# A change to a kernel

A Trainium2 kernel in raw Bass. Each change is traced through the code before it is run; then its result is given, and at the end why.

## The inputs

From the reference program:

~~~python
kernel_name = 'mk_dlrm_tower_d1_rec_r8_702ea5'
~~~

The reference program's inputs, by name, type and shape:

~~~text
r_dense_x: float32 [2048, 128]
ids: int32 [2048, 26]
tbl_0: float32 [1250, 128]
tbl_1: float32 [12500, 128]
tbl_2: float32 [1250, 128]
tbl_3: float32 [125000, 128]
tbl_4: float32 [1250, 128]
tbl_5: float32 [1250, 128]
tbl_6: float32 [1000, 128]
tbl_7: float32 [1000, 128]
tbl_8: float32 [12500, 128]
tbl_9: float32 [1000, 128]
tbl_10: float32 [1000, 128]
tbl_11: float32 [1000, 128]
tbl_12: float32 [1000, 128]
tbl_13: float32 [1250, 128]
tbl_14: float32 [12500, 128]
tbl_15: float32 [1000, 128]
tbl_16: float32 [1000, 128]
tbl_17: float32 [12500, 128]
tbl_18: float32 [12500, 128]
tbl_19: float32 [1000, 128]
tbl_20: float32 [12500, 128]
tbl_21: float32 [1250, 128]
tbl_22: float32 [1000, 128]
tbl_23: float32 [1250, 128]
tbl_24: float32 [1250, 128]
tbl_25: float32 [12500, 128]
W_top1: float32 [479, 512]
b_top1: float32 [512]
W_top2: float32 [512, 256]
b_top2: float32 [256]
W_top3: float32 [256, 1]
~~~

## The kernel

This version passes the check below. Lines that stand in the diff are not repeated here, as marked.

~~~python
from contextlib import ExitStack
import concourse.bass as bass
from concourse import mybir
F32 = mybir.dt.float32
F32R = mybir.dt.float32r
I32 = mybir.dt.int32
ALU = mybir.AluOpType
ACT = mybir.ActivationFunctionType
B, D, F = 2048, 128, 26
NF = F + 1
H1, H2 = 512, 256
P = 128
SLOT = 32
TILE = P
PAIR = 2 * TILE
STEPS = B // PAIR
S4 = P // SLOT
GROUPS = TILE // S4
JB = 7
JS = S4 * JB
GW = 256
SETG = 4
SETS = GROUPS // SETG
N1, N2 = H1 // P, H2 // P
OH_FIELDS = (6, 7, 9, 10, 11, 12, 15)
OH_ROWS = 1000
KT = 8
# ... lines 28 to 36 stand in the diff
OS = NG + 1
# ... lines 38 to 44 stand in the diff
        sb = lambda name, shape, dt=F32: ctx.enter_context(nc.sbuf_tensor(name, shape, dt))
# ... lines 46 to 52 stand in the diff
        w3_sb = sb("w3_sb", [P, N2])
        b1_sb = sb("b1_sb", [P, N1])
# ... lines 55 to 91 stand in the diff
        quad_transposed = sem("quad_transposed")
        quad_h = sem("quad_h")
        quad_l = sem("quad_l")
        x_kept = sem("x_kept")
# ... lines 96 to 102 stand in the diff
        h1_h = sem("h1_h")
        h1_l = sem("h1_l")
        w2_done = sem("w2_done")
        h2_made = sem("h2_made")
        w3_done = sem("w3_done")
        y_made = sem("y_made")
        y_turned = sem("y_turned")
        y_out = sem("y_out")
        block = ctx.enter_context(nc.Block())
        f32 = lambda ap: ap.bitcast(F32)
# ... lines 113 to 123 stand in the diff
            for a in range(2):
                ks = slice(KH * a, KH * (a + 1))
                chunks.append((rows_of[:, ks, :], OH_P, tab[0:OH_P, n, 0, ks, :], tab[0:OH_P, n, 1, ks, :]))
        TAB_CHUNKS = len(chunks)
        for jj in range(JB + 1):
            src = w1_pairs[:, jj, :] if jj < JB else w1_dense
            chunks.append((src, P, w1_sb[:, 0, jj, :], w1_sb[:, 1, jj, :]))
# ... lines 131 to 153 stand in the diff
                    for k in range(QUADS):
                        if not first:
                            pool.wait_ge(quad_transposed, 2 * QUADS * t - 2 * QUADS + QUADS * u + k + 1)
                            pool.sem_inc(room_seen, 1)
                        for v in quad_slots[k]:
                            if v < NG:
                                f = GATHERED[v]
                                pool.indirect_dma_start(
                                    out=rows[u][:, v, :], out_offset=None, in_=gathered[v],
                                    in_offset=bass.IndirectOffsetOnAxis(ap=idx[u][:, f:f + 1], axis=0),
                                ).then_inc(rows_in[u][k], 16)
            gather(0, True)
            with pool.Fori(1, STEPS) as t:
                gather(t, False)
        @block.sync
        def _(sp):
            def load(t, u, first):
                if not first:
                    sp.wait_ge(rows_in[u][QUADS - 1], ROWS_IN[-1] * t)
                sp.dma_start(idx[u][:], ids_t[2 * t + u]).then_inc(idx_in[u], 16)
                if not first:
                    sp.wait_ge(quad_transposed, 2 * QUADS * t - QUADS * (1 - u))
# ... lines 176 to 191 stand in the diff
                    load_ids(t + 1, False)
                spread(t, 0, first)
                if not last:
# ... lines 195 to 206 stand in the diff
            step(STEPS - 1, False, True)
            sp.wait_ge(y_made, STEPS + 1)
            sp.dma_start(out.rearrange("(t p) o -> t (p o)", p=TILE), y_rows[:]).then_inc(y_out, 16)
# ... lines 210 to 390 stand in the diff
                    pe.wait_ge(quad_l, 2 * QUADS * t + m - 1)
                pe.wait_ge(rows_in[u][k], ROWS_IN[k] * t + ROWS_IN[k])
                if XS in quad_slots[k]:
                    pe.wait_ge(x_in[u], 16 * t + 16)
# ... lines 395 to 436 stand in the diff
                    for n in range(N2):
# ... lines 438 to 471 stand in the diff
def kernel(**inputs):
    import numpy as np
    import concourse.bacc as bacc
    from concourse.bass_utils import run_bass_kernel_spmd
    arrays = {name: np.ascontiguousarray(a) for name, a in inputs.items()}
    arrays["ids_oh"] = np.ascontiguousarray(arrays["ids"][:, list(OH_FIELDS)].T)
    w1 = arrays.pop("W_top1")
    pairs = NF * (NF - 1) // 2
    row = np.zeros((NF, NF), np.int64)
    a, b = np.triu_indices(NF, k=1)
    row[a, b] = row[b, a] = np.arange(pairs)
    i, j = np.nonzero(~np.eye(NF, dtype=bool))
    vec = np.array(SLOT_OF)
    laid = np.zeros((S4, SLOT, JB, H1), w1.dtype)
    laid[j // JB, i, j % JB] = w1[row[vec[i], vec[j]]]
    arrays["w1_pairs"] = laid.reshape(P, JB, H1)
    arrays["w1_dense"] = np.ascontiguousarray(w1[pairs:])
    arrays["w2"] = np.ascontiguousarray(arrays.pop("W_top2").reshape(N1, P, H2).transpose(1, 0, 2))
    arrays["w3"] = np.ascontiguousarray(arrays.pop("W_top3").reshape(N2, P).T)
    arrays["b1"] = np.ascontiguousarray(arrays.pop("b_top1").reshape(N1, P).T)
    arrays["b2"] = np.ascontiguousarray(arrays.pop("b_top2").reshape(N2, P).T)
    nc = bacc.Bacc("TRN2", target_bir_lowering=False, num_devices=1)
    ap = {name: nc.dram_tensor(name, a.shape, mybir.dt.from_np(a.dtype), kind="ExternalInput").ap()
          for name, a in arrays.items()}
    out = nc.dram_tensor("y", (B, 1), F32, kind="ExternalOutput").ap()
    tower_kernel(nc, ap["r_dense_x"], ap["ids"], ap["ids_oh"], [ap[f"tbl_{f}"] for f in GATHERED],
                 [ap[f"tbl_{f}"] for f in OH_FIELDS], ap["w1_pairs"], ap["w1_dense"],
                 ap["w2"], ap["w3"], ap["b1"], ap["b2"], out)
    return run_bass_kernel_spmd(nc, [arrays], core_ids=[0]).results[0]["y"]
~~~

## The check

Each version is built for the chip and then run in the instruction-level simulator with its race detector on. The run must end, and the outputs must be finite and agree with the reference within bounds. A version can fail by a data race, a semaphore race, a deadlock, NaN or inf, wrong values, a read of memory that it has not written, or a refusal by the build. The simulator fills memory that was never written with NaN and refuses most reads of bytes that still belong to an earlier tile. The race detector takes semaphore waits and drains, with what follows from them, as order. Queue order serves between TensorE's matmuls and transposes, except in the row-tile case below; on another engine it does not order a compute instruction's write after an earlier compute instruction's read, whatever the distance. It also counts as data races, when nothing orders them, two engines on one PSUM bank and 32-partition quadrant, reads included; two matmuls from different row tiles of one tiling mode into one bank and quadrant; and two Pool instructions in which different Q7 cores both read or both write the same 16 partitions, the cores being counted from each operand's start partition. A wait on an engine's compute instruction covers its earlier compute instructions. Most reads of SBUF or PSUM bytes last written under another tensor's name are refused, padding included.

## Change 1, to the kernel above

~~~diff
--- before.py
+++ after.py
@@ -28,9 +28,13 @@
 OH_P = OH_ROWS // KT
 KH = KT // 2
 NOH = len(OH_FIELDS)
-HALVES = 2 * NOH
 ITEMS = [list(range(i, min(NOH, i + 2))) for i in range(0, NOH, 2)]
 NI = len(ITEMS)
+FILLS = [(i, k, 4 // len(tb)) for i, tb in enumerate(ITEMS) for k in range(0, KT, 4 // len(tb))]
+NFILL = len(FILLS)
+EARLY = 2
+EARLY_T = ITEMS[EARLY - 1][-1] + 1
+FIRST_LATE = next(h for h, f in enumerate(FILLS) if f[0] == EARLY)
 GATHERED = tuple(f for f in range(F) if f not in OH_FIELDS)
 NG = len(GATHERED)
 XS = NG
@@ -38,7 +42,12 @@
 SLOT_OF = GATHERED + (F,) + OH_FIELDS
 QF = 4
 QUADS = (NG + 1) // QF
-assert QUADS * QF == NG + 1 and NI % 2 == 0
+assert QUADS * QF == NG + 1 and NI - EARLY == 2 and NFILL % 2 == 0 and FIRST_LATE == SETS
+LATE = [("fill", FIRST_LATE), ("fill", FIRST_LATE + 1)]
+for _k in range(QUADS):
+    LATE += [("quad", _k)] + ([("fill", FIRST_LATE + 2 + _k)] if FIRST_LATE + 2 + _k < NFILL else [])
+AHEAD = [("fill", h) for h in range(FIRST_LATE)]
+L1_FROM = 2
 def tower_kernel(nc, x, ids, ids_oh, gathered, oh_tables, w1_pairs, w1_dense, w2, w3, b1, b2, out):
     ctx = ExitStack()
     with ctx:
@@ -46,7 +55,8 @@
         ps = lambda name, shape: ctx.enter_context(nc.psum_tensor(name, shape, F32))
         sem = lambda name: ctx.enter_context(nc.semaphore(name))
         ident = sb("ident", [P, P])
-        row_of = sb("row_of", [P, KT], I32)
+        first_row_i = sb("first_row_i", [P, 1], I32)
+        first_row = sb("first_row", [P, 1])
         tab = sb("tab", [P, NOH, 2, KT, D], F32R)
         w1_sb = sb("w1_sb", [P, 2, JB + 1, H1], F32R)
         w2_sb = sb("w2_sb", [P, 2, N1, H2], F32R)
@@ -55,37 +65,41 @@
         b2_sb = sb("b2_sb", [P, N2])
         idx = [sb(f"idx{u}", [P, F], I32) for u in range(2)]
         rows = [sb(f"rows{u}", [P, NG + 1, D]) for u in range(2)]
-        ids_b = sb("ids_b", [P, NOH, PAIR], I32)
-        onehot = [sb(f"onehot{r}", [P, KH, PAIR], F32R) for r in range(2)]
+        ids_b = sb("ids_b", [P, NOH, PAIR])
+        onehot = [sb(f"onehot{r}", [P, 4 * PAIR], F32R) for r in range(2)]
         emb = sb("emb", [P, GROUPS, 2, S4, SLOT], F32R)
-        emb_oh = sb("emb_oh", [P, NOH, TILE])
+        held = [sb("held0", [P, EARLY_T, TILE]),
+                sb("held1", [P, NOH, TILE])]
+        x_held = sb("x_held", [P, 2, S4, GROUPS], F32R)
         xz = sb("xz", [P, 2, 2, S4, GROUPS], F32R)
         gram = [sb(f"gram{u}", [P, JS, GROUPS]) for u in range(2)]
-        zh = sb("zh", [P, 2 * S4, JB, GROUPS], F32R)
-        zl = sb("zl", [P, 2 * S4, JB, GROUPS], F32R)
+        zh = sb("zh", [P, 2, S4, JB, GROUPS], F32R)
+        zl = sb("zl", [P, 2, S4, JB, GROUPS], F32R)
         h1 = sb("h1", [P, N1, PAIR])
         h1h = sb("h1h", [P, N1, PAIR], F32R)
         h1l = sb("h1l", [P, N1, PAIR], F32R)
-        h2 = sb("h2", [P, N2, PAIR])
+        h2 = h1[:, 0:N2, :]
         y_sb = sb("y_sb", [P, 2 * STEPS])
         y_rows = sb("y_rows", [2 * STEPS, TILE])
+        turn = [nc.dram_tensor(f"turn{u}", (S4, SLOT, S4, JB * GROUPS), F32).ap() for u in range(2)]
         ps_t = [ps(f"ps_t{i}", [P, QF, TILE]) for i in range(2)]
         ps_g = [ps(f"ps_g{i}", [P, SETG, GW]) for i in range(2)]
         ps_m = [ps(f"ps_m{i}", [P, 2, PAIR]) for i in range(2)]
         consts_made = sem("consts_made")
         small_in = sem("small_in")
-        chunk_in = [sem(f"chunk_in{r}") for r in range(4)]
+        chunk_in = [sem(f"chunk_in{r}") for r in range(3)]
         chunk_h = sem("chunk_h")
         chunk_l = sem("chunk_l")
         pads_zeroed = sem("pads_zeroed")
         room_seen = sem("room_seen")
         idx_in = [sem(f"idx_in{u}") for u in range(2)]
         ids_in = sem("ids_in")
+        ids_less = sem("ids_less")
         x_in = [sem(f"x_in{u}") for u in range(2)]
         rows_in = [[sem(f"rows_in{u}_{k}") for k in range(QUADS)] for u in range(2)]
         onehot_made = sem("onehot_made")
         onehot_used = sem("onehot_used")
-        item_h = sem("item_h")
+        item_out = sem("item_out")
         item_l = sem("item_l")
         held_h = sem("held_h")
         held_l = sem("held_l")
@@ -96,7 +110,8 @@
         set_done = sem("set_done")
         set_h = sem("set_h")
         set_moved = sem("set_moved")
-        gram_spread = [sem(f"gram_spread{u}") for u in range(2)]
+        gram_out = [sem(f"gram_out{u}") for u in range(2)]
+        z_in = [sem(f"z_in{u}") for u in range(2)]
         z_h = sem("z_h")
         z_l = sem("z_l")
         w1_done = sem("w1_done")
@@ -113,11 +128,9 @@
         x_t = x.rearrange("(t p) d -> t p d", p=TILE)
         ids_t = ids.rearrange("(t p) f -> t p f", p=TILE)
         quad_slots = [range(k * QF, (k + 1) * QF) for k in range(QUADS)]
-        SPREADS = 16 * S4 * S4
         ROWS_IN = [16 * sum(v < NG for v in quad_slots[k]) for k in range(QUADS)]
-        ORDER = [w for k in range(max(NI, QUADS)) for w in
-                 ([("item", k)] if k < NI else []) + ([("quad", k)] if k < QUADS else [])]
-        item_fills = [2 * ITEMS[i][-1] + 2 for i in range(NI)]
+        fills_to = [max(h for h, f in enumerate(FILLS) if f[0] == i) + 1 for i in range(NI)]
+        ends_item = {n - 1: i for i, n in enumerate(fills_to)}
         chunks = []
         for n in range(NOH):
             rows_of = oh_tables[n].rearrange("(p k) d -> p k d", k=KT)
@@ -131,23 +144,26 @@
         for a in range(2):
             cs = slice(a * N1 // 2, (a + 1) * N1 // 2)
             chunks.append((w2[:, cs, :], P, w2_sb[:, 0, cs, :], w2_sb[:, 1, cs, :]))
-        flat = [t[:].rearrange("p a b -> p (a b)") for t in (h1, gram[0], gram[1])]
-        stages = [flat[0][:, 0:512], flat[0][:, 512:1024], flat[1][:, 0:512], flat[2][:, 0:512]]
+        STAGES = [t[:].rearrange("p a b -> p (a b)")[:, 0:512] for t in (h1, gram[0], gram[1])]
+        NS = len(STAGES)
         def staged(c):
-            src, parts, hi, _ = chunks[c]
-            at = stages[c % 4][0:parts, :]
+            _, parts, hi, _ = chunks[c]
+            at = STAGES[c % NS][0:parts, :]
             return at if len(hi.shape) == 2 else at.rearrange("p (a b) -> p a b", a=hi.shape[1])
-        def by_vector(part, slots):
-            return emb[:, :, part, :, slots.start:slots.stop].rearrange("p g s f -> p f g s")
+        def by_vector(part, a, b):
+            return emb[:, :, part, :, a:b].rearrange("p g s f -> p f g s")
         def grouped(ap):
             return ap.rearrange("p f (g s) -> p f g s", s=S4)
+        def columns(h):
+            _, _, kb = FILLS[h]
+            return onehot[h % 2][0:OH_P, :].rearrange("p (k n b) -> p k n b", k=kb, b=PAIR)
         @block.gpsimd
         def _(pool):
             nc.gpsimd.memset(ident[:], 0.0).then_inc(consts_made, 1)
             pool.wait_ge(consts_made, 1)
             nc.gpsimd.affine_select(out=ident[:], in_=ident[:], compare_op=ALU.not_equal, fill=1.0, base=0,
                                     pattern=[[-1, P]], channel_multiplier=1).then_inc(consts_made, 1)
-            nc.gpsimd.iota(row_of[:], pattern=[[1, KT]], base=0, channel_multiplier=KT).then_inc(consts_made, 1)
+            nc.gpsimd.iota(first_row_i[:], pattern=[[1, 1]], base=0, channel_multiplier=-KT).then_inc(consts_made, 1)
             def gather(t, first):
                 for u in range(2):
                     pool.wait_ge(idx_in[u], 16 * t + 16)
@@ -176,16 +192,20 @@
                 sp.dma_start(rows[u][:, XS, :], x_t[2 * t + u]).then_inc(x_in[u], 16)
             def load_ids(t, first):
                 if not first:
-                    sp.wait_ge(onehot_made, HALVES * t)
-                sp.dma_start(ids_b[:], ids_oh[:, bass.ts(t, PAIR)].partition_broadcast(P)).then_inc(ids_in, 16)
+                    sp.wait_ge(onehot_made, NFILL * t)
+                sp.dma_start(ids_b[:].bitcast(I32), ids_oh[:, bass.ts(t, PAIR)].partition_broadcast(P)
+                             ).then_inc(ids_in, 16)
             def spread(t, u, first):
+                sp.wait_ge(set_moved, 2 * SETS * t + SETS * (u + 1))
+                for s in range(S4):
+                    sp.dma_start(turn[u][:, :, s, :].rearrange("q i c -> i q c"),
+                                 gram[u][SLOT * s:SLOT * (s + 1), :, :].rearrange("i (q j) g -> i q (j g)", q=S4)
+                                 ).then_inc(gram_out[u], 16)
                 if not first and u == 0:
                     sp.wait_ge(w1_done, 2 * t)
-                sp.wait_ge(set_moved, 2 * SETS * t + SETS * (u + 1))
-                for s in range(S4):
-                    for q in range(S4):
-                        sp.dma_start(f32(zl[SLOT * q:SLOT * (q + 1), S4 * u + s, :, :]),
-                                     gram[u][SLOT * s:SLOT * (s + 1), JB * q:JB * (q + 1), :]).then_inc(gram_spread[u], 16)
+                sp.wait_ge(gram_out[u], 16 * S4 * t + 16 * S4)
+                sp.dma_start(f32(zl[:, u]).rearrange("p s j g -> p (s j g)"),
+                             turn[u].rearrange("q i s c -> (q i) (s c)")).then_inc(z_in[u], 16)
             def step(t, first, last):
                 if not last:
                     load(t + 1, 0, False)
@@ -195,12 +215,13 @@
                     load(t + 1, 1, False)
                 spread(t, 1, first)
             load(0, 0, True)
-            load(0, 1, True)
             load_ids(0, True)
             for c, (src, _, _, _) in enumerate(chunks):
-                if c >= 4:
-                    sp.wait_ge(chunk_l, c - 3)
-                sp.dma_start(staged(c), src).then_inc(chunk_in[c % 4], 16)
+                if c >= NS:
+                    sp.wait_ge(chunk_l, c - NS + 1)
+                sp.dma_start(staged(c), src).then_inc(chunk_in[c % NS], 16)
+                if c == NS:
+                    load(0, 1, True)
             step(0, True, False)
             with sp.Fori(1, STEPS - 1) as t:
                 step(t, False, False)
@@ -210,181 +231,257 @@
             sp.wait_ge(y_out, 16)
         @block.scalar
         def _(act):
-            for dst, src in ((b1_sb, b1), (b2_sb, b2), (w3_sb, w3)):
-                act.dma_start(dst[:], src).then_inc(small_in, 16)
-            for c, (_, _, hi, _) in enumerate(chunks):
-                act.wait_ge(chunk_in[c % 4], 16 * (c // 4 + 1))
-                nc.scalar.copy(hi, staged(c)).then_inc(chunk_h, 1)
-            act.wait_ge(chunk_l, len(chunks))
-            act.wait_ge(small_in, 48)
+            def chunk(c):
+                act.wait_ge(chunk_in[c % NS], 16 * (c // NS + 1))
+                nc.scalar.copy(chunks[c][2], staged(c)).then_inc(chunk_h, 1)
+            def less(t):
+                act.wait_ge(ids_in, 16 * t + 16)
+                nc.scalar.activation(ids_b[:], ids_b[:].bitcast(I32), ACT.Identity,
+                                     bias=first_row[:, 0:1]).then_inc(ids_less, 1)
             def item(t, i):
-                act.wait_ge(onehot_used, HALVES * t + item_fills[i])
+                act.wait_ge(onehot_used, NFILL * t + fills_to[i])
                 a, n = ITEMS[i][0], len(ITEMS[i])
-                nc.scalar.copy(emb_oh[:, a:a + n, :], ps_m[i % 2][:, 0:n, TILE:PAIR])
-                nc.scalar.copy(by_vector(0, slice(OS + a, OS + a + n)),
-                               grouped(ps_m[i % 2][:, 0:n, 0:TILE])).then_inc(item_h, 1)
+                nc.scalar.copy(held[1][:, a:a + n, :], ps_m[i % 2][:, 0:n, TILE:PAIR])
+                src = ps_m[i % 2][:, 0:n, 0:TILE]
+                if i < EARLY:
+                    nc.scalar.copy(held[0][:, a:a + n, :], src).then_inc(item_out, 1)
+                else:
+                    nc.scalar.copy(by_vector(0, OS + a, OS + a + n), grouped(src)).then_inc(item_out, 1)
+            def unhold(t, u):
+                if isinstance(t, int) and t == 0 and u == 0:
+                    act.wait_ge(item_out, EARLY)
+                n = held[u].shape[1]
+                nc.scalar.copy(by_vector(0, OS, OS + n), grouped(held[u][:])).then_inc(held_h, 1)
             def quad(t, u, k):
                 m = QUADS * u + k
                 act.wait_ge(quad_transposed, 2 * QUADS * t + m + 1)
-                nc.scalar.copy(by_vector(0, slice(QF * k, QF * (k + 1))), grouped(ps_t[m % 2][:])).then_inc(quad_h, 1)
-            def move_sets(t, u, first):
-                for c in range(SETS):
-                    act.wait_ge(set_done, 2 * SETS * t + SETS * u + c + 1)
-                    if c == 0 and not first:
-                        act.wait_ge(gram_spread[u], SPREADS * t)
-                    for s in range(S4):
-                        ss = slice(SLOT * s, SLOT * (s + 1))
-                        last = nc.scalar.activation(
-                            gram[u][ss, 0:NF, SETG * c:SETG * (c + 1)].rearrange("p j g -> p g j"),
-                            ps_g[c % 2][ss, :, JS * s:JS * s + NF], ACT.Copy, scale=0.5)
-                    last.then_inc(set_h, 1)
+                nc.scalar.copy(by_vector(0, QF * k, QF * (k + 1)), grouped(ps_t[m % 2][:])).then_inc(quad_h, 1)
+            def move_set(t, u, c, first):
+                act.wait_ge(set_done, 2 * SETS * t + SETS * u + c + 1)
+                if c == 0 and not first:
+                    act.wait_ge(gram_out[u], 16 * S4 * t)
+                for s in range(S4):
+                    ss = slice(SLOT * s, SLOT * (s + 1))
+                    last = nc.scalar.activation(
+                        gram[u][ss, 0:NF, SETG * c:SETG * (c + 1)].rearrange("p j g -> p g j"),
+                        ps_g[c % 2][ss, :, JS * s:JS * s + NF], ACT.Copy, scale=0.5)
+                last.then_inc(set_h, 1)
             def split_z(t, u):
-                act.wait_ge(gram_spread[u], SPREADS * t + SPREADS)
-                us = slice(S4 * u, S4 * (u + 1))
-                nc.scalar.copy(zh[:, us], f32(zl[:, us])).then_inc(z_h, 1)
-            def layer1(t):
-                for n in range(N1):
-                    act.wait_ge(w1_done, 2 * t + n // 2 + 1)
+                act.wait_ge(z_in[u], 16 * t + 16)
+                nc.scalar.copy(zh[:, u], f32(zl[:, u])).then_inc(z_h, 1)
+            def layer1(t, bank):
+                act.wait_ge(w1_done, 2 * t + bank + 1)
+                for i in range(2):
+                    n = 2 * bank + i
                     for to in (h1, h1h):
-                        last = nc.scalar.activation(to[:, n, :], ps_m[n // 2][:, n % 2, :], ACT.Relu,
-                                                    bias=b1_sb[:, n:n + 1])
+                        last = nc.scalar.activation(to[:, n, :], ps_m[bank][:, i, :], ACT.Relu, bias=b1_sb[:, n:n + 1])
                     last.then_inc(h1_h, 1)
             def layer2(t):
                 act.wait_ge(w2_done, t + 1)
                 for n in range(N2):
                     last = nc.scalar.activation(h2[:, n, :], ps_m[0][:, n, :], ACT.Relu, bias=b2_sb[:, n:n + 1])
                 last.then_inc(h2_made, 1)
-            def step(t, first):
+            def step(t, first, last):
                 if not first:
                     act.wait_ge(set_done, 2 * SETS * t)
                     act.wait_ge(x_kept, 2 * t)
-                    act.wait_ge(held_l, t)
-                for what, k in ORDER:
-                    item(t, k) if what == "item" else quad(t, 0, k)
-                if not first:
-                    split_z(t - 1, 1)
-                    layer1(t - 1)
-                move_sets(t, 0, first)
-                if not first:
-                    layer2(t - 1)
+                    act.wait_ge(held_l, 2 * t)
+                    unhold(t, 0)
+                for what, k in (AHEAD if first else []) + LATE:
+                    if what == "quad":
+                        quad(t, 0, k)
+                    elif k in ends_item:
+                        item(t, ends_item[k])
+                        if first and k == FIRST_LATE - 1:
+                            unhold(t, 0)
+                    if first and what == "fill" and k >= 4:
+                        for c in range(TAB_CHUNKS + (k - 4), min(len(chunks), TAB_CHUNKS + k - 3)):
+                            chunk(c)
+                if first:
+                    act.wait_ge(chunk_l, len(chunks))
+                for c in range(SETS):
+                    if c == L1_FROM and not first:
+                        split_z(t - 1, 1)
+                    move_set(t, 0, c, first)
+                    if c == L1_FROM + 2 and not first:
+                        layer1(t - 1, 0)
+                if not first:
+                    layer1(t - 1, 1)
                 act.wait_ge(x_kept, 2 * t + 1)
-                nc.scalar.copy(by_vector(0, slice(OS, NF)), grouped(emb_oh[:])).then_inc(held_h, 1)
+                unhold(t, 1)
                 for k in range(QUADS):
                     quad(t, 1, k)
-                move_sets(t, 1, first)
+                if not first:
+                    layer2(t - 1)
+                if not last:
+                    less(t + 1)
+                for c in range(SETS):
+                    move_set(t, 1, c, first)
+                    if not last and c - 1 in ends_item:
+                        if ends_item[c - 1] == 0:
+                            act.wait_ge(held_l, 2 * t + 2)
+                        item(t + 1, ends_item[c - 1])
+                if not last:
+                    item(t + 1, EARLY - 1)
                 split_z(t, 0)
-            step(0, True)
-            with act.Fori(1, STEPS) as t:
-                step(t, False)
+            for dst, src in ((b1_sb, b1), (b2_sb, b2), (w3_sb, w3)):
+                act.dma_start(dst[:], src).then_inc(small_in, 16)
+            act.wait_ge(consts_made, 4)
+            less(0)
+            for c in range(TAB_CHUNKS):
+                chunk(c)
+            act.wait_ge(small_in, 48)
+            step(0, True, False)
+            with act.Fori(1, STEPS - 1) as t:
+                step(t, False, False)
+            step(STEPS - 1, False, True)
             split_z(STEPS - 1, 1)
-            layer1(STEPS - 1)
+            layer1(STEPS - 1, 0)
+            layer1(STEPS - 1, 1)
             layer2(STEPS - 1)
         @block.vector
         def _(dve):
-            nc.vector.memset(f32(emb[:, :, :, :, NF:SLOT].rearrange("p g h s f -> p (g h s) f")), 0.0)
-            for c, (_, _, hi, lo) in enumerate(chunks):
+            def chunk(c):
                 dve.wait_ge(chunk_h, c + 1)
+                _, _, hi, lo = chunks[c]
                 nc.vector.tensor_tensor(lo, staged(c), f32(hi), ALU.subtract).then_inc(chunk_l, 1)
-            for u in range(2):
-                nc.vector.memset(gram[u][:, NF:JS, :], 0.0).then_inc(pads_zeroed, 1)
-            dve.wait_ge(consts_made, 3)
             def fill(t, h, first):
-                n, a = h // 2, h % 2
+                i, k0, kb = FILLS[h]
                 if h == 0:
-                    dve.wait_ge(ids_in, 16 * t + 16)
+                    dve.wait_ge(ids_less, t + 1)
                 if h >= 2 or not first:
-                    dve.wait_ge(onehot_used, HALVES * t + h - 1)
-                for k in range(KH):
-                    last = nc.vector.tensor_scalar(onehot[h % 2][0:OH_P, k, :], ids_b[0:OH_P, n, :],
-                                                   row_of[0:OH_P, KH * a + k:KH * a + k + 1], None, ALU.is_equal)
+                    dve.wait_ge(onehot_used, NFILL * t + h - 1)
+                for k in range(kb):
+                    a, n = ITEMS[i][0], len(ITEMS[i])
+                    last = nc.vector.tensor_scalar(columns(h)[:, k], ids_b[0:OH_P, a:a + n, :], float(k0 + k), None,
+                                                   ALU.is_equal)
                 last.then_inc(onehot_made, 1)
             def item(t, i):
-                dve.wait_ge(item_h, NI * t + i + 1)
-                a, n = ITEMS[i][0], len(ITEMS[i])
-                slots = slice(OS + a, OS + a + n)
-                nc.vector.tensor_tensor(by_vector(1, slots), grouped(ps_m[i % 2][:, 0:n, 0:TILE]),
-                                        f32(by_vector(0, slots)), ALU.subtract).then_inc(item_l, 1)
+                dve.wait_ge(item_out, NI * t + i + 1)
+                a, n = OS + ITEMS[i][0], OS + ITEMS[i][-1] + 1
+                nc.vector.tensor_tensor(by_vector(1, a, n), grouped(ps_m[i % 2][:, 0:n - a, 0:TILE]),
+                                        f32(by_vector(0, a, n)), ALU.subtract).then_inc(item_l, 1)
+            def unhold(t, u):
+                dve.wait_ge(held_h, 2 * t + u + 1)
+                n = held[u].shape[1]
+                nc.vector.tensor_tensor(by_vector(1, OS, OS + n), grouped(held[u][:]), f32(by_vector(0, OS, OS + n)),
+                                        ALU.subtract).then_inc(held_l, 1)
             def quad(t, u, k):
                 m = QUADS * u + k
-                slots = slice(QF * k, QF * (k + 1))
+                a, n = QF * k, QF * (k + 1)
                 dve.wait_ge(quad_h, 2 * QUADS * t + m + 1)
-                nc.vector.tensor_tensor(by_vector(1, slots), grouped(ps_t[m % 2][:]), f32(by_vector(0, slots)),
+                nc.vector.tensor_tensor(by_vector(1, a, n), grouped(ps_t[m % 2][:]), f32(by_vector(0, a, n)),
                                         ALU.subtract).then_inc(quad_l, 1)
-            def keep_x(t, u, first):
+            def keep_x(t, u):
                 dve.wait_ge(quad_l, 2 * QUADS * t + QUADS * (u + 1))
-                if u == 0 and not first:
+                to = xz[:, :, 1] if u else x_held[:]
+                nc.vector.tensor_copy(to.rearrange("p h s g -> p g h s"), f32(emb[:, :, :, :, XS])).then_inc(x_kept, 1)
+            def unhold_x(t, first):
+                if not first:
                     dve.wait_ge(w1_done, 2 * t)
-                nc.vector.tensor_copy(xz[:, :, u].rearrange("p h s g -> p g h s"),
-                                      f32(emb[:, :, :, :, XS])).then_inc(x_kept, 1)
-            def move_sets(t, u):
-                for c in range(SETS):
-                    dve.wait_ge(set_h, 2 * SETS * t + SETS * u + c + 1)
-                    for s in range(S4):
-                        ss = slice(SLOT * s, SLOT * (s + 1))
-                        to = gram[u][ss, 0:NF, SETG * c:SETG * (c + 1)].rearrange("p j g -> p g j")
-                        last = nc.vector.tensor_tensor(to, ps_g[c % 2][ss, :, JS * (S4 + s):JS * (S4 + s) + NF], to, ALU.add)
-                    last.then_inc(set_moved, 1)
+                dve.wait_ge(x_kept, 2 * t + 1)
+                nc.vector.tensor_copy(xz[:, :, 0], f32(x_held[:]))
+            def move_set(t, u, c):
+                dve.wait_ge(set_h, 2 * SETS * t + SETS * u + c + 1)
+                for s in range(S4):
+                    ss = slice(SLOT * s, SLOT * (s + 1))
+                    to = gram[u][ss, 0:NF, SETG * c:SETG * (c + 1)].rearrange("p j g -> p g j")
+                    last = nc.vector.tensor_tensor(to, ps_g[c % 2][ss, :, JS * (S4 + s):JS * (S4 + s) + NF], to, ALU.add)
+                last.then_inc(set_moved, 1)
             def split_z(t, u):
                 dve.wait_ge(z_h, 2 * t + u + 1)
-                us = slice(S4 * u, S4 * (u + 1))
-                nc.vector.tensor_tensor(zl[:, us], f32(zl[:, us]), f32(zh[:, us]), ALU.subtract).then_inc(z_l, 1)
-            def layer1(t):
-                for n in range(N1):
+                nc.vector.tensor_tensor(zl[:, u], f32(zl[:, u]), f32(zh[:, u]), ALU.subtract).then_inc(z_l, 1)
+            def layer1(t, bank):
+                for n in range(2 * bank, 2 * bank + 2):
                     dve.wait_ge(h1_h, N1 * t + n + 1)
                     nc.vector.tensor_tensor(h1l[:, n, :], h1[:, n, :], f32(h1h[:, n, :]), ALU.subtract).then_inc(h1_l, 1)
             def keep_y(t):
                 dve.wait_ge(w3_done, t + 1)
                 nc.vector.tensor_copy(y_sb[:, bass.ts(t, 2)], ps_m[1][:, 0, 0:2]).then_inc(y_made, 1)
-            def step(t, first):
-                filled = 0
-                for what, k in ORDER:
-                    if what == "item":
-                        until = min(HALVES, item_fills[k] + 2)
-                        for h in range(filled, until):
-                            fill(t, h, first)
-                        filled = until
-                        item(t, k)
-                    else:
+            def step(t, first, last):
+                if first:
+                    fill(t, 0, True)
+                    fill(t, 1, True)
+                else:
+                    unhold(t, 0)
+                for what, k in (AHEAD if first else []) + LATE:
+                    if what == "quad":
                         quad(t, 0, k)
-                if not first:
-                    split_z(t - 1, 1)
-                    layer1(t - 1)
-                keep_x(t, 0, first)
-                move_sets(t, 0)
-                dve.wait_ge(held_h, t + 1)
-                nc.vector.tensor_tensor(by_vector(1, slice(OS, NF)), grouped(emb_oh[:]),
-                                        f32(by_vector(0, slice(OS, NF))), ALU.subtract).then_inc(held_l, 1)
+                        continue
+                    if k + 2 < NFILL:
+                        fill(t, k + 2, first)
+                    if k in ends_item and k >= FIRST_LATE:
+                        item(t, ends_item[k])
+                    if first and k == FIRST_LATE - 1:
+                        unhold(t, 0)
+                    if first and k >= 4:
+                        for c in range(TAB_CHUNKS + (k - 4), min(len(chunks), TAB_CHUNKS + k - 3)):
+                            chunk(c)
+                keep_x(t, 0)
+                if first:
+                    for u in range(2):
+                        nc.vector.memset(gram[u][:, NF:JS, :], 0.0)
+                for c in range(SETS):
+                    if c == L1_FROM and not first:
+                        split_z(t - 1, 1)
+                    move_set(t, 0, c)
+                    if c == L1_FROM + 2 and not first:
+                        layer1(t - 1, 0)
+                if not first:
+                    layer1(t - 1, 1)
+                unhold_x(t, first)
+                unhold(t, 1)
                 for k in range(QUADS):
                     quad(t, 1, k)
-                keep_x(t, 1, first)
-                if not first:
-                    keep_y(t - 1)
-                move_sets(t, 1)
+                keep_x(t, 1)
+                if not last:
+                    fill(t + 1, 0, False)
+                    fill(t + 1, 1, False)
+                for c in range(SETS):
+                    move_set(t, 1, c)
+                    if c == 0 and not first:
+                        keep_y(t - 1)
+                    if not last and c > 0:
+                        fill(t + 1, c + 1, False)
+                if not last:
+                    fill(t + 1, FIRST_LATE + 1, False)
                 split_z(t, 0)
-            step(0, True)
-            with dve.Fori(1, STEPS) as t:
-                step(t, False)
+            nc.vector.memset(f32(emb[:, :, :, :, NF:SLOT].rearrange("p g h s f -> p (g h s) f")), 0.0
+                             ).then_inc(pads_zeroed, 1)
+            dve.wait_ge(consts_made, 3)
+            nc.vector.tensor_copy(first_row[:], first_row_i[:]).then_inc(consts_made, 1)
+            for c in range(TAB_CHUNKS):
+                chunk(c)
+            step(0, True, False)
+            with dve.Fori(1, STEPS - 1) as t:
+                step(t, False, False)
+            step(STEPS - 1, False, True)
             split_z(STEPS - 1, 1)
-            layer1(STEPS - 1)
+            layer1(STEPS - 1, 0)
+            layer1(STEPS - 1, 1)
             keep_y(STEPS - 1)
             dve.wait_ge(y_turned, 1)
             nc.vector.tensor_copy(y_rows[:].rearrange("t (g s) -> t s g", s=S4),
                                   ps_t[0][0:2 * STEPS, 0, :].rearrange("t (s g) -> t s g", s=S4)).then_inc(y_made, 1)
         @block.tensor
         def _(pe):
-            def item(t, i, first):
-                if i >= 2:
-                    pe.wait_ge(item_l, NI * t + i - 1)
-                for n, tb in enumerate(ITEMS[i]):
-                    for a in range(2):
-                        h = 2 * tb + a
-                        pe.wait_ge(onehot_made, HALVES * t + h + 1)
-                        for k in range(KH):
-                            for part in range(2):
-                                last = nc.tensor.matmul(ps_m[i % 2][:, n, :], tab[0:OH_P, tb, part, KH * a + k, :],
-                                                        onehot[h % 2][0:OH_P, k, :],
-                                                        start=(a, k, part) == (0, 0, 0), stop=(a, k, part) == (1, KH - 1, 1))
-                        last.then_inc(onehot_used, 1)
+            def fill(t, h, first):
+                i, k0, kb = FILLS[h]
+                if h == 0 and not first:
+                    pe.wait_ge(h2_made, t - 1)
+                if i == 1 and h == fills_to[0] and not first:
+                    pe.wait_ge(y_made, t - 1)
+                if i >= 2 and h == fills_to[i - 1]:
+                    pe.wait_ge(item_out, NI * t + i - 1)
+                pe.wait_ge(onehot_made, NFILL * t + h + 1)
+                for k in range(kb):
+                    for n, tb in enumerate(ITEMS[i]):
+                        for part in range(2):
+                            last = nc.tensor.matmul(ps_m[i % 2][:, n, :], tab[0:OH_P, tb, part, k0 + k, :],
+                                                    columns(h)[:, k, n, :], start=(k0, k, n, part) == (0, 0, 0, 0),
+                                                    stop=(k0 + k, n, part) == (KT - 1, len(ITEMS[i]) - 1, 1),
+                                                    skip_group_check=True)
+                last.then_inc(onehot_used, 1)
             def quad(t, u, k, first):
                 m = QUADS * u + k
                 if m >= 2 or not first:
@@ -395,42 +492,44 @@
                 for i, v in enumerate(quad_slots[k]):
                     last = nc.tensor.transpose(ps_t[m % 2][:, i, :], rows[u][:, v, :], ident[:])
                 last.then_inc(quad_transposed, 1)
-            def products(t, u, first):
-                pe.wait_ge(quad_l, 2 * QUADS * t + QUADS * (u + 1))
-                if u == 0:
-                    pe.wait_ge(item_l, NI * t + NI)
-                else:
-                    pe.wait_ge(held_l, t + 1)
-                for c in range(SETS):
-                    if c >= 2 or u == 1 or not first:
-                        pe.wait_ge(set_moved, 2 * SETS * t + SETS * u + c - 1)
-                    for i in range(SETG):
-                        g = SETG * c + i
-                        last = nc.tensor.matmul(ps_g[c % 2][:, i, 0:2 * S4 * JS],
-                                                emb[:, g, 0].rearrange("p s f -> p (s f)"),
-                                                emb[:, g, :, :, 0:JS].rearrange("p h s f -> p (h s) f"),
-                                                start=True, stop=True)
-                    last.then_inc(set_done, 1)
-            def three(to, w, cols, blocks):
-                terms = [(w[:, wp, b, cols], v[vp]) for wp, vp in ((0, 0), (0, 1), (1, 0)) for b, v in enumerate(blocks)]
-                for n, (lhs, rhs) in enumerate(terms):
-                    last = nc.tensor.matmul(to, lhs, rhs, start=n == 0, stop=n == len(terms) - 1)
-                return last
-            def layer1(t):
-                pe.wait_ge(z_l, 2 * t + 2)
-                pe.wait_ge(x_kept, 2 * t + 2)
-                blocks = [(zh[:, :, jj, :], zl[:, :, jj, :]) for jj in range(JB)]
-                blocks.append([xz[:, h].rearrange("p u s g -> p (u s g)") for h in range(2)])
-                for n in range(N1):
-                    last = three(ps_m[n // 2][:, n % 2, :], w1_sb, slice(P * n, P * (n + 1)), blocks)
-                    if n % 2:
+            def products(t, u, c, first):
+                if c == 0:
+                    pe.wait_ge(quad_l, 2 * QUADS * t + QUADS * (u + 1))
+                    pe.wait_ge(held_l, 2 * t + u + 1)
+                    if u == 0:
+                        pe.wait_ge(item_l, (NI - EARLY) * t + NI - EARLY)
+                if c >= 2 or u == 1 or not first:
+                    pe.wait_ge(set_moved, 2 * SETS * t + SETS * u + c - 1)
+                for i in range(SETG):
+                    g = SETG * c + i
+                    last = nc.tensor.matmul(ps_g[c % 2][:, i, 0:2 * S4 * JS],
+                                            emb[:, g, 0].rearrange("p s f -> p (s f)"),
+                                            emb[:, g, :, :, 0:JS].rearrange("p h s f -> p (h s) f"),
+                                            start=True, stop=True)
+                last.then_inc(set_done, 1)
+            def terms(w, blocks, n):
+                cols = slice(P * n, P * (n + 1))
+                return [(w[:, wp, b, cols], v[vp]) for wp, vp in ((0, 0), (0, 1), (1, 0)) for b, v in enumerate(blocks)]
+            z_blocks = [[v[:, :, :, jj, :].rearrange("p u s g -> p (u s) g") for v in (zh, zl)] for jj in range(JB)]
+            z_blocks.append([xz[:, h].rearrange("p u s g -> p (u s g)") for h in range(2)])
+            L1 = [(n, i, *lr) for n in range(N1) for i, lr in enumerate(terms(w1_sb, z_blocks, n))]
+            per_block = len(L1) // N1
+            def layer1(t, part, parts):
+                if part == 0:
+                    pe.wait_ge(z_l, 2 * t + 2)
+                    pe.wait_ge(x_kept, 2 * t + 2)
+                for n, i, lhs, rhs in L1[part * len(L1) // parts:(part + 1) * len(L1) // parts]:
+                    last = nc.tensor.matmul(ps_m[n // 2][:, n % 2, :], lhs, rhs, start=i == 0, stop=i == per_block - 1)
+                    if n % 2 and i == per_block - 1:
                         last.then_inc(w1_done, 1)
-            def layer2(t):
-                pe.wait_ge(h1_l, N1 * t + N1)
-                for n in range(N2):
-                    last = three(ps_m[0][:, n, :], w2_sb, slice(P * n, P * (n + 1)),
-                                 [(h1h[:, c, :], h1l[:, c, :]) for c in range(N1)])
-                last.then_inc(w2_done, 1)
+            def layer2(t, n):
+                if n == 0:
+                    pe.wait_ge(h1_l, N1 * t + N1)
+                tt = terms(w2_sb, [(h1h[:, c, :], h1l[:, c, :]) for c in range(N1)], n)
+                for i, (lhs, rhs) in enumerate(tt):
+                    last = nc.tensor.matmul(ps_m[0][:, n, :], lhs, rhs, start=i == 0, stop=i == len(tt) - 1)
+                if n == N2 - 1:
+                    last.then_inc(w2_done, 1)
             def layer3(t):
                 pe.wait_ge(h2_made, t + 1)
                 for u in range(2):
@@ -438,34 +537,39 @@
                         last = nc.tensor.matmul(ps_m[1][:, 0, u:u + 1], h2[:, n, TILE * u:TILE * (u + 1)],
                                                 w3_sb[:, n:n + 1], start=n == 0, stop=n == N2 - 1)
                 last.then_inc(w3_done, 1)
-            def step(t, first):
-                for what, k in ORDER:
-                    if what == "item":
-                        if k == 1 and not first:
-                            pe.wait_ge(quad_l, 2 * QUADS * t)
-                        item(t, k, first)
+            def step(t, first, last):
+                for what, k in (AHEAD if first else []) + LATE:
+                    if what == "quad":
+                        quad(t, 0, k, first)
                     else:
-                        quad(t, 0, k, first)
-                if not first:
-                    pe.wait_ge(item_l, NI * t + NI)
-                    layer1(t - 1)
-                products(t, 0, first)
-                if not first:
-                    layer2(t - 1)
+                        if first and FILLS[k][1] == 0:
+                            pe.wait_ge(chunk_l, 2 * ITEMS[FILLS[k][0]][-1] + 2)
+                        fill(t, k, True)
+                for c in range(SETS):
+                    if c >= L1_FROM and not first:
+                        layer1(t - 1, c - L1_FROM, SETS - L1_FROM)
+                    products(t, 0, c, first)
                 for k in range(QUADS):
                     quad(t, 1, k, first)
-                if not first:
-                    layer3(t - 1)
-                products(t, 1, first)
+                    if k in (1, 2) and not first:
+                        layer2(t - 1, k - 1)
+                for c in range(SETS):
+                    products(t, 1, c, first)
+                    if c == 0 and not first:
+                        layer3(t - 1)
+                    if not last:
+                        fill(t + 1, c, first)
             pe.wait_ge(consts_made, 3)
-            pe.wait_ge(pads_zeroed, 2)
+            pe.wait_ge(pads_zeroed, 1)
             pe.wait_ge(small_in, 48)
+            step(0, True, False)
             pe.wait_ge(chunk_l, len(chunks))
-            step(0, True)
-            with pe.Fori(1, STEPS) as t:
-                step(t, False)
-            layer1(STEPS - 1)
-            layer2(STEPS - 1)
+            with pe.Fori(1, STEPS - 1) as t:
+                step(t, False, False)
+            step(STEPS - 1, False, True)
+            layer1(STEPS - 1, 0, 1)
+            for n in range(N2):
+                layer2(STEPS - 1, n)
             layer3(STEPS - 1)
             pe.wait_ge(y_made, STEPS)
             nc.tensor.transpose(ps_t[0][0:2 * STEPS, 0, :], y_sb[:], ident[:]).then_inc(y_turned, 1)
~~~

### Trace

1. Hunks in order.
- Constants: `FILLS` gives NFILL=14 (items 0-2: kb=2, four fills each; item 3: kb=4, two), `fills_to`=[4,8,12,14], EARLY_T=4, FIRST_LATE=8=SETS. NG=19, QUADS=5, `LATE` = f8,f9,q0,f10,q1,f11,q2,f12,q3,f13,q4.
- Buffers: `first_row`, float `ids_b`, doubled `onehot`, `held`, `x_held`, `h2` inside `h1`, DRAM `turn`.
- Semaphores: three `chunk_in`, `ids_less`, `item_out`, `gram_out`, `z_in`.
- `STAGES`: three staging areas, h1, gram0, gram1.
- Pool: new iota.
- SP: `spread` through `turn`, `load(0,1)` moved.
- ACT, DVE, PE: fills 0-7 run one step ahead; layer 1 interleaved with products; W chunks inside step 0; waits on `ps_m[0]`, `ps_m[1]` renumbered.

2. SBUF growth, bytes per partition. tab 57344, w1_sb 32768, w2_sb 8192, rows 20480, ids_b 7168, onehot 8192, emb 32768, held 5632, x_held 1024, xz 2048, gram 7168, zh+zl 14336, h1/h1h/h1l 12288, ident 512, y and small tiles about 900. Total about 210,800. Net change: +4096 (onehot) +2048 (held) +1024 (x_held) −2048 (h2) = about +5.1 KiB. The Trainium skill, SBUF — State Buffer, gives 224 KiB less 16 KiB scratch, about 208 KiB; about 2 KiB remain. It fits by this sum.

3. Chunks. 14 table + 8 W1 + 2 W2 = 24. In step 0, ACT and DVE run `range(14+(k-4), min(24, 14+k-3))` for k=4..13: chunks 14..23, all ten. SP waits `chunk_l >= c-2` before reusing stage c%3. `load(0,1)` after chunk 3 feeds Pool only, and PE needs rows[1] much later. PE first-step fills wait `chunk_l` 4, 8, 12, 14. No cycle here. The gram pad memset follows DVE's own chunk 22, 23 reads of gram columns 0:512; the pad row 27 is columns 864:896, so no overlap.

4. `consts_made`: Pool gives 3, DVE one more after waiting 3; ACT waits 4. Only DVE's increment can reach 4. PE's wait for 3 is met by Pool's third before DVE's fourth can fire. Closed.

5. `ids_b` in place. `less(t+1)` waits `ids_in`; SP's reload waits `onehot_made >= 14(t+1)`, the end of fill 13 of step t, which comes after `ids_less`. DVE fill 0 waits `ids_less >= t+1`. Values: id − 8p compared with k0+k, matching `(p k)` rows. Ordered.

6. Late fills and `ps_m`. PE f8 of step t (item 2, bank of `ps_m[0]`) waits `item_out >= 4t+1`, ACT's copy of item 0. f12 waits `item_out >= 4t+2`. Item 0 and 1 have no DVE read. `start` is set only on the first matmul in the bank, n=0; n=1 finds its bits clear and overwrites, the idiom that the Trainium skill, PSUM — Partial Sum Buffer, allows. Good.

7. Layer 1 against the item reads. `layer1(t-1, 0, 6)` writes `ps_m[0]` at c=2, after `products(t,0,0)` waited `item_l >= 2t+2`, which covers DVE's items 2 and 3 and, through `item_out`, ACT's. The removed wait is replaced.

8. Early fill 0 against ACT's layer 2 read of `ps_m[0]`. PE in step t, second loop: `products(t,1,0)`, `layer3(t-1)`, `fill(t+1,0)`. `layer3(t-1)` waits `h2_made >= t` before the fill, so the fill's own weaker `h2_made >= t-1` (argument t+1 gives t) does no harm. Closed by `layer3`.

9. Early fill 4 against `keep_y`. `fill(t+1,4,first)` writes `ps_m[1]` with item 1. With argument t+1 the wait is `y_made >= (t+1)-1 = t`. `keep_y(t-1)` is the t-th increment: keep_y(0) gives 1 in step 1. So t is exactly right, and step 8's value t is also right. Closed.

10. `layer3(t-1)` writes `ps_m[1][:,0,0:2]` after ACT's `layer1(t-1,1)` read: `layer2` waited `h1_l >= 4t`, downstream. Fine.

11. `h2` inside `h1`. ACT `layer2(t-1)` writes h1[:,0:2] after `w2_done`, which follows `h1_l`. ACT `layer1(t,0)` rewrites it after `w1_done`, a later PE instruction than layer 3. Ordered.

12. `held` reuse. `item(t+1,0)` waits `held_l >= 2t+2`, covering DVE's reads of held0 and held1 and, through `held_h`, ACT's. Items 2, 3 of step t write held1[4:7] after the step-start wait `held_l >= 2t`. `unhold(t,0)` reads held0 written by ACT's `item(t,1)` without a wait for t≥1. Does anything cover it? ACT waits `held_l >= 2t` and `x_kept >= 2t`, both DVE instructions earlier than that item; `set_done >= 16t` is `products(t-1,1,7)`, issued before `fill(t,7)` and with no wait on `item_out`. Between them lies only `split_z(t-1,0)`, whose wait is `z_in[0]`, reached through `set_moved >= 16(t-1)+8`, far earlier. So the order rests on ACT's queue alone. The check denies queue order for a write after a read; for a read after a write it lists only waits and drains as order. For t=0 the code adds `act.wait_ge(item_out, EARLY)`, where the write is adjacent. The passing code read `emb_oh` after waits that covered the writes through DVE. Whether distance of one instruction suffices in the detector is not stated; the Vector page measures that one intervening op removes staleness, on DVE.

13. DVE neighbours. `unhold_x` writes xz[:,:,0] with no increment; PE `layer1` waits `x_kept >= 2t+2`, the later `keep_x(t,1)`, which covers it. `keep_x(t,0)` rewrites `x_held` after `unhold_x(t-1)` read it; it waits `quad_l`, a later DVE instruction, which covers the read. The gram pad memsets have no increment; SP reads them after `set_moved`, later DVE work. DVE `unhold(t,0)` writes emb part 1 after `held_h`, which follows ACT's `set_done` and `x_kept` waits.

14. emb rewrite at u=1. ACT `unhold(t,1)` follows its wait `set_done >= 16t+8` in `move_set(t,0,7)` and `x_kept >= 2t+1`. It reads held1, whose item 2, 3 writes are covered through `item_l`, products and `set_done`. Fine.

15. `turn`. The writes to turn[u] in step t follow the read of step t-1: `set_moved >= 16t+8` for u=0 follows DVE `split_z(t-1,0)`, after `z_in`. For u=1, `split_z(t-1,1)` precedes `move_set(t,0,2)`. zl[:,0] rewrite waits `w1_done >= 2t`; PE's layer 1 runs up to c=7 needing `z_l >= 2t`, from spread(t-1,1), already issued. Layout: turn[q,i,s,(j g)] to partition (q i), as before.

16. Weighing. No deadlock, count or layout error appears; space fits narrowly. The one open place is step 12: from step 1 on, ACT reads held0 that its own `item(t,0)` and `item(t,1)` wrote, with no wait on `item_out`. Item 0 is covered by nothing either, since `item_out >= 4t+1` is awaited by PE only at f8, later. This holds on every schedule, so the forecast is a data race on `held0`, with a pass as the alternative if queue distance is accepted.

Verdict before the run: it fails with a data race (chance of passing: 42 in 100).

### Result

The version failed with a data race.

~~~text
RaceCondition: Single-core race (core 0)
READ(held0) without proper synchronization with prior op WRITE(held0) which is Activation instruction #117, but this READ is only synchronized with Activation instructions through #111.
Prior Instruction I-695 : ACT TensorCopy out=[dt.float32@held0_set+256:[[512, 128], [1, 256]]] in=[dt.float32@ps_m1_set:[[512, 128], [256, 2], [1, 128]]]  update:S[item_out]++1
Current Instruction I-710 : ACT TensorCopy wait:S[held_l]>=R[Activation_tmp_706] out=[dt.float32r@emb_set+20:[[8192, 128], [1, 4], [256, 32], [32, 4]]] in=[dt.float32@held0_set:[[512, 128], [1, 512]]]  update:S[held_h]++1
~~~

## Trying a fix

Step 12 found this: ACT I-710, `unhold`, reads `held0` while ordered only through Activation #111; I-695, #117, is item 1's copy from `ps_m1`. The repair must wait for `item_out` at `NI * t + EARLY` in every step, right where `held[0]` is read.

~~~diff
--- before.py
+++ after.py
@@ -249,6 +249,6 @@
                     nc.scalar.copy(by_vector(0, OS + a, OS + a + n), grouped(src)).then_inc(item_out, 1)
             def unhold(t, u):
-                if isinstance(t, int) and t == 0 and u == 0:
-                    act.wait_ge(item_out, EARLY)
+                if u == 0:
+                    act.wait_ge(item_out, NI * t + EARLY)
                 n = held[u].shape[1]
                 nc.scalar.copy(by_vector(0, OS, OS + n), grouped(held[u][:])).then_inc(held_h, 1)
~~~

Four items per completed step plus two early ones give exactly 4t+2 increments, all issued by ACT before the read, so the wait is reachable and covers both copies into `held0`. Later increments follow the wait on ACT. `held1` is already covered through `item_l`, the products and `set_done`. The remaining risk is a second fault hidden by this one, in the reused PSUM banks or in `h2` inside `h1`; their recounted waits hold. Chance of passing: 82 in 100.

The patched version passed the check.

The pass confirms the count and the forecast: `NI * t + EARLY` is reachable at every step and orders both copies into `held0`, and no hidden second fault appeared; the patched version was not run on a chip. The patch cures the fault. The wait names work that ACT has already issued ahead of the read, so early fills, parked items and interleaved layers all remain, and `held[1]` needs no mend.

## Why change 1 failed

The deciding rule comes from the check: a read after a write on ACT needs a wait or a drain, and one intervening instruction does not supply it. The passing kernel's read of `emb_oh` was covered through `item_h`, `item_l` and `set_done`.

The chip case is unsettled. The Trainium skill, VectorE: DVE Perf Modes, measures stale same-engine reads and their removal by one intervening DVE op; here `split_z` intervenes, but on ScalarE.

The trace in hindsight. The forecast was right. Step 12 decided it, naming item 1's write; the message settles that one intervening instruction is not order. Space fit, and the patched version passed with all else unchanged.

False steps:
- Steps 1 and 2, "doubled `onehot`", "+4096 (onehot)": `[P, KH, PAIR]` and `[P, 4 * PAIR]` both take 4096 bytes per buffer; the net change is about +1000 bytes.
- Step 8, "weaker": both waits are `h2_made >= t`.
- Step 16, "Item 0 is covered by nothing either": it precedes ACT's set 5, which `products(t, 1, 7)` follows through `set_h` and `set_moved >= 16t+14`, and ACT waits on that `set_done`. This second fault does not exist.
- Step 3, "feeds Pool only": `load(0, 1)` also brings `x_t` into `rows[1][:, XS, :]` and raises `x_in[1]`, on which PE waits in the quad that holds `XS`. The conclusion of no cycle is unharmed.

To carry over. When work is moved a step ahead and parked in an SBUF tile that the same engine reads back, check on a middle trip that a wait or a drain covers the last write, through its own increment or that of a later compute instruction of the same engine. A wait guarded by `t == 0` covers one trip only.
